# A change to a kernel

A Trainium2 kernel in Tile for eight cores. Each change is traced through the code before it is run; then its result is given, and at the end why.

## The inputs

From the reference program:

~~~python
kernel_name = 'mk_seq_postln_d1_jaxref_r8_1b7d3c'
_drawn_inputs = setup_float32
def setup_float32(seed: int=0):
    np.random.seed(seed)
    _w = jnp.asarray
    def _L0_attn_setup():
        import jax, jax.numpy as jnp
        import numpy as np
        H, P, N, DM = (32, 64, 64, 128)
        DI = H * P
        TH = H * (N // 2)
        DPROJ = 2 * DI + 2 * N + H + TH + H
        def _rms(x, w, eps=1e-05):
            return x * jax.lax.rsqrt(jnp.mean(x * x, -1, keepdims=True) + eps) * w
        key = jax.random.key(0)
        ks = jax.random.split(key, 5)
        return {'u': jax.random.normal(ks[0], (2, 256, DM), jnp.float32), 'in_proj_w': jax.random.normal(ks[1], (DPROJ, DM), jnp.float32) * (1.0 / np.sqrt(DM)), 'dt_bias': jax.random.normal(ks[2], (H,), jnp.float32), 'A_log': jnp.log(jax.random.uniform(ks[3], (H,), jnp.float32, 1.0, 16.0)), 'D': jnp.ones((H,), jnp.float32), 'B_norm_w': jnp.ones((N,), jnp.float32), 'C_norm_w': jnp.ones((N,), jnp.float32), 'B_bias': jnp.ones((H, N), jnp.float32), 'C_bias': jnp.ones((H, N), jnp.float32), 'norm_w': jnp.ones((DI,), jnp.float32), 'out_proj_w': jax.random.normal(ks[4], (DM, DI), jnp.float32) * (1.0 / np.sqrt(DI))}
    _L0_attn_in = _L0_attn_setup()
    def _L0_ffn_setup():
        import jax, jax.numpy as jnp
        import numpy as np
        TOP_K = 2
        CAP_FACTOR = 1.25
        MIN_CAPACITY = 4
        key = jax.random.key(0)
        k1, k2, k3, k4 = jax.random.split(key, 4)
        B, T, C, E = (8, 256, 128, 8)
        x = jax.random.normal(k1, (B, T, C), dtype=jnp.float32)
        w_g = jax.random.normal(k2, (E, C), dtype=jnp.float32) * 0.02
        c_fc = jax.random.normal(k3, (E, C, 4 * C), dtype=jnp.float32) * 0.02
        c_proj = jax.random.normal(k4, (E, 4 * C, C), dtype=jnp.float32) * 0.02
        return {'x': x, 'w_g': w_g, 'c_fc': c_fc, 'c_proj': c_proj}
    _L0_ffn_in = _L0_ffn_setup()
    _d = {'L0_attn_u': _L0_attn_in['u'], 'L0_attn_in_proj_w': _L0_attn_in['in_proj_w'], 'L0_attn_dt_bias': _L0_attn_in['dt_bias'], 'L0_attn_A_log': _L0_attn_in['A_log'], 'L0_attn_D': _L0_attn_in['D'], 'L0_attn_B_norm_w': _L0_attn_in['B_norm_w'], 'L0_attn_C_norm_w': _L0_attn_in['C_norm_w'], 'L0_attn_B_bias': _L0_attn_in['B_bias'], 'L0_attn_C_bias': _L0_attn_in['C_bias'], 'L0_attn_norm_w': _L0_attn_in['norm_w'], 'L0_attn_out_proj_w': _L0_attn_in['out_proj_w'], 'L0_ffn_w_g': _L0_ffn_in['w_g'], 'L0_ffn_c_fc': _L0_ffn_in['c_fc'], 'L0_ffn_c_proj': _L0_ffn_in['c_proj']}
    _x0 = _d['L0_attn_u']
    _d['L0_attn_u'] = jax.random.normal(jax.random.fold_in(jax.random.key(0), 1), (8, 256, 128), dtype=_x0.dtype)
    del _x0
    return _d
def setup_float32(seed=0):
    import zlib
    import numpy as np
    out = dict(_drawn_inputs(seed))
    spreads = {'L0_attn_D': (1.0, 0.6),
     'L0_attn_B_norm_w': (1.0, 0.6),
     'L0_attn_C_norm_w': (1.0, 0.6),
     'L0_attn_B_bias': (1.0, 0.6),
     'L0_attn_C_bias': (1.0, 0.6),
     'L0_attn_norm_w': (1.0, 0.2)}
    factors = {'L0_ffn_w_g': 3.229, 'L0_ffn_c_fc': 3.105, 'L0_ffn_c_proj': 2.85}
    for name, (base, spread) in spreads.items():
        noise = np.random.default_rng([zlib.crc32(name.encode()), seed]).standard_normal(out[name].shape)
        drawn = base * np.exp(spread * noise) if base else spread * noise
        out[name] = jnp.asarray(drawn.astype(out[name].dtype))
    for name, factor in factors.items():
        out[name] = (out[name] * factor).astype(out[name].dtype)
    return out
def setup_inputs():
    return {k: jnp.asarray(v).astype(jnp.bfloat16) for k, v in setup_float32(0).items()}
~~~

## The kernel

This version passes the check below.

~~~python
import numpy as np
import ml_dtypes
import concourse.bass as bass
import concourse.tile as tile
from concourse import mybir
BF = mybir.dt.bfloat16
F16 = mybir.dt.float16
F32 = mybir.dt.float32
F32R = mybir.dt.float32r
ACT = mybir.ActivationFunctionType
OP = mybir.AluOpType
AX = mybir.AxisListType
MAGIC = 12582912.0
INV2PI = float(np.float32(1.0 / (2.0 * np.pi)))
TWOPI = 6.2831845
CAP = 640.0
def input_shard_spec():
    return {"L0_attn_u": (("core_a", "core_b", "hbm"), None, None)}
def _constants():
    s = np.arange(128)[:, None]
    t = np.arange(128)[None, :]
    c = np.zeros((128, 6, 128), np.float32)
    c[:, 0] = s == t
    c[:, 1] = -(s == t).astype(np.float32)
    c[:, 2] = s <= t
    c[:, 3] = s < t
    c[:, 4] = np.where(s > t, -1e30, 0.0)
    c[:, 5, 0:32] = (s % 32) == np.arange(32)[None, :]
    h = np.arange(128)
    c[:, 5, 32:40] = (h[:, None] // 4) == np.arange(8)[None, :]
    c[:, 5, 40:44] = (h[:, None] % 4) == np.arange(4)[None, :]
    return c.reshape(128, 768).astype(ml_dtypes.bfloat16)
def kernel(tc, ins, outs):
    nc = tc.nc
    u = ins["L0_attn_u"]
    W = ins["L0_attn_in_proj_w"]
    out = outs[0]
    cst_d = nc.inline_tensor(_constants(), name="kcst")
    ltm = np.zeros((8, 8, 2, 2, 8), np.float32)
    low = (np.arange(8)[None, :] < np.arange(8)[:, None])[:, :, None]
    ltm[:, :, 0, 0] = ltm[:, :, 1, 1] = low
    ltm[:, :, 1, 0] = 1.0
    lt_d = nc.inline_tensor(ltm.reshape(8, 256), name="klt")
    pid = nc.sync.partition_id()
    from contextlib import ExitStack
    es = ExitStack()
    with es:
        es.enter_context(nc.allow_non_contiguous_dma(reason="small parameter layouts"))
        P = es.enter_context(tc.tile_pool(name="const", bufs=1))
        WK = es.enter_context(tc.tile_pool(name="work", bufs=2))
        RO = es.enter_context(tc.tile_pool(name="ropool", bufs=5))
        EP = es.enter_context(tc.tile_pool(name="epool", bufs=4))
        MP = es.enter_context(tc.tile_pool(name="mpool", bufs=3))
        PS = bass.MemoryType.PSUM
        pre = ExitStack()
        psP = pre.enter_context(tc.tile_pool(name="psP", bufs=3, space=PS))
        psQ = pre.enter_context(tc.tile_pool(name="psQ", bufs=1, space=PS))
        psD = pre.enter_context(tc.tile_pool(name="psD", bufs=2, space=PS))
        es.enter_context(tc.manual_schedule())
        def tP(): return psP.tile([128, 512], F32, name="tP", tag="P")
        def tD(): return psD.tile([128, 2, 512], F32, name="tD", tag="D")
        mm = nc.tensor.matmul
        V = nc.vector
        S = nc.scalar
        G = nc.gpsimd
        SY = nc.sync
        EXPSET = "natural_log_exp_and_others"
        SILUSET = "silu_and_others"
        S.preload_act_table_set(EXPSET)
        uT = P.tile([128, 256], BF, name="uT")
        wT = P.tile([128, 1216], BF, name="wT")
        un = P.tile([128, 2, 128], BF, name="un")
        cst = P.tile([128, 6, 128], BF, name="cst")
        SY.dma_start_transpose(out=wT[:], in_=W[4096:5312, :])
        SY.dma_start_transpose(out=uT[:], in_=u[0, :, :])
        SY.dma_start(out=un[:], in_=u[0, :, :].rearrange("(b p) d -> p b d", p=128))
        SY.dma_start(out=cst[:], in_=cst_d[:, :].rearrange("p (c f) -> p c f", c=6))
        dtb = P.tile([1, 32], BF, name="dtb")
        S.dma_start(out=dtb[:], in_=ins["L0_attn_dt_bias"][:].unsqueeze(0))
        prm = P.tile([32, 2], BF, name="prm")
        S.dma_start(out=prm[:, 0:1], in_=ins["L0_attn_A_log"][:].rearrange("(h o) -> h o", o=1))
        prow = P.tile([25, 128], BF, name="prow")
        bc32 = P.tile([32, 4, 32], BF, name="bc32")
        for k, nm in enumerate(("L0_attn_B_norm_w", "L0_attn_C_norm_w")):
            G.dma_start(out=prow[24:25, 64 * k:64 * k + 64], in_=ins[nm][:].unsqueeze(0))
        G.dma_start(out=bc32[:, 0:2, :], in_=ins["L0_attn_B_bias"][:, :].rearrange("h (c j) -> h c j", c=2))
        G.dma_start(out=bc32[:, 2:4, :], in_=ins["L0_attn_C_bias"][:, :].rearrange("h (c j) -> h c j", c=2))
        wxz = P.tile([128, 2, 2048], BF, name="wxz", tag="A8")
        wxT, wzT = wxz[:, 0], wxz[:, 1]
        SY.dma_start_transpose(out=wxT, in_=W[2048:4096, :])
        SY.dma_start_transpose(out=wzT, in_=W[0:2048, :])
        SY.dma_start(out=prow[16:24, :], in_=ins["L0_ffn_w_g"][:, :])
        SY.dma_start(out=prow[0:16, :], in_=ins["L0_attn_norm_w"][:].rearrange("(c p) -> c p", p=128))
        SY.dma_start(out=prm[:, 1:2], in_=ins["L0_attn_D"][:].rearrange("(h o) -> h o", o=1))
        woT = P.tile([128, 16, 128], BF, name="woT", tag="C4")
        SY.dma_start_transpose(out=woT[:], in_=ins["L0_attn_out_proj_w"][:, :])
        u2 = P.tile([128, 2, 128], BF, name="u2")
        lt = P.tile([128, 256], F32, name="lt", tag="av")
        cpj = P.tile([128, 32, 128], BF, name="cpj")
        I = cst[:, 0, :]
        NI = cst[:, 1, :]
        UT = cst[:, 2, :]
        UTS = cst[:, 3, :]
        NEG = cst[:, 4, :]
        onesb = P.tile([128, 256], BF, name="onesb")
        V.memset(onesb[:], 1.0)
        zerob = P.tile([128, 128], BF, name="zerob")
        V.memset(zerob[:], 0.0)
        onesf = P.tile([32, 256], F32, name="onesf")
        V.memset(onesf[:], 1.0)
        hpi = P.tile([128, 1], F32, name="hpi")
        V.memset(hpi[:], 1.5707963)
        cbias = P.tile([128, 1], F32, name="cbias")
        V.memset(cbias[:], 1e-5)
        arl = P.tile([128, 2, 8, 256], BF, name="arl")
        ones2 = float(np.array([0x3F803F80], np.uint32).view(np.float32)[0])
        G.memset(arl[:].rearrange("p k h t -> p (k h t)").bitcast(F32), ones2)
        xpad = P.tile([128, 2, 16, 3, 64], F32R, name="xpad")
        G.memset(xpad[:, :, :, 1, :].bitcast(F32), 0.0)
        om = P.tile([32, 257], F32, name="om")
        V.memset(om[:, 256:257], 0.0)
        irep = P.tile([128, 4, 4, 32], BF, name="irep")
        nih = P.tile([128, 128], F16, name="nih")
        G.tensor_copy(nih[:], NI)
        G.tensor_copy(irep[:], I.rearrange("p (c j) -> p c j", c=4).unsqueeze(2).to_broadcast([128, 4, 4, 32]))
        wBC = P.tile([128, 4, 4, 32], BF, name="wBC")
        V.tensor_copy(wBC[:], wT[:, 0:128].rearrange("p (c j) -> p c j", c=4).unsqueeze(2).to_broadcast([128, 4, 4, 32]))
        def warm(t, n):
            for _ in range(n):
                mm(t, lhsT=zerob[:], rhs=onesb[:].unsqueeze(1).to_broadcast([128, 2, 256]), start=True, stop=True)
        trig = P.tile([128, 8, 2, 256], F16, name="trig")
        xd = P.tile([128, 2, 2048], F16, name="xd")
        sz = P.tile([128, 16, 256], F32, name="sz")
        yw = P.tile([128, 16, 384], F32R, name="yw")
        angt, krt = {}, {}
        def ang(p):
            ps = angt[p] = tP()[:]
            for j in range(2):
                hg = 2 * p + j
                for w in range(2):
                    mm(ps[:, 256 * j:256 * j + 256], lhsT=wT[:, 160 + 128 * hg:288 + 128 * hg], rhs=cuh[:, w], start=(j + w == 0), stop=(w == 1), skip_group_check=True)
        def kround(p):
            kr = krt[p] = WK.tile([128, 512], F16, name="kr", tag="kr")
            V.tensor_scalar(kr[:], angt[p], MAGIC, MAGIC, op0=OP.add, op1=OP.subtract)
        def nk(p):
            for j in range(2):
                mm(angt[p][:, 256 * j:256 * j + 256], lhsT=nih[:], rhs=krt[p][:, 256 * j:256 * j + 256], start=False, stop=True, skip_group_check=True)
        def absf(p):
            V.tensor_scalar(angt[p].bitcast(mybir.dt.int32), angt[p].bitcast(mybir.dt.int32), 0x7FFFFFFF, None, op0=OP.bitwise_and)
        def sin(p):
            S.activation(trig[:, 2 * p:2 * p + 2, 0, :], angt[p].rearrange("p (j f) -> p j f", j=2), ACT.Sin, scale=TWOPI)
        def cos(p):
            S.activation(trig[:, 2 * p:2 * p + 2, 1, :], angt[p].rearrange("p (j f) -> p j f", j=2), ACT.Sin, scale=-TWOPI, bias=hpi[:])
        def xproj(t, b, k):
            mm(t, lhsT=uT[:, 128 * b:128 * b + 128], rhs=wxT[:, 512 * k:512 * k + 512], start=True, stop=True)
            return lambda: S.copy(xpad[:, b, 4 * k:4 * k + 4, 0:3:2, :], t.rearrange("p (a h f) -> p a h f", a=4, h=2))
        def xdmul0(lo, hi):
            G.tensor_tensor(xd[:, :, 128 * lo:128 * hi].rearrange("p b (a h f) -> p (b a) h f", h=2, f=64) if hi - lo == 1 else
                            xd[:, :, 128 * lo:128 * hi].rearrange("p b (a h f) -> p b a h f", h=2, f=64),
                            xpad[:, :, lo, 0:3:2, :].bitcast(F32) if hi - lo == 1 else xpad[:, :, lo:hi, 0:3:2, :].bitcast(F32),
                            dgT[:, :, 2 * lo:2 * hi].unsqueeze(3).to_broadcast([128, 2, 2, 64]) if hi - lo == 1 else
                            dgT[:, :, 2 * lo:2 * hi].rearrange("p b (a h) -> p b a h", h=2).unsqueeze(4).to_broadcast([128, 2, hi - lo, 2, 64]),
                            op=OP.mult)
        def xdmul(b, k):
            a = 4 * k
            G.tensor_tensor(xd[:, b, 128 * a:128 * a + 512].rearrange("p (a h f) -> p a h f", a=4, h=2),
                            xpad[:, b, a:a + 4, 0:3:2, :].bitcast(F32),
                            dgT[:, b, 2 * a:2 * a + 8].rearrange("p (a h) -> p a h", h=2).unsqueeze(3).to_broadcast([128, 4, 2, 64]),
                            op=OP.mult)
        def zproj(q):
            t = tD()
            for j in range(4):
                mm(t[:, j // 2, 256 * (j % 2):256 * (j % 2) + 256], lhsT=wzT[:, 128 * (4 * q + j):128 * (4 * q + j) + 128],
                   rhs=uT[:], start=True, stop=True)
            return lambda: S.activation(sz[:, 4 * q:4 * q + 4].rearrange("p (b a) f -> p b (a f)", b=2), t[:], ACT.Silu)
        def wo(k):
            G.tensor_tensor(yw[:, 4 * k:4 * k + 4, 0:128], woT[:, 4 * k:4 * k + 4, :],
                            nwp[:, 4 * k:4 * k + 4].unsqueeze(2).to_broadcast([128, 4, 128]), op=OP.mult)
        ros, bbs, pcs, qss = {}, {}, {}, {}
        def bias(hg, cs=(0, 1, 2, 3), on_act=False):
            if 0 in cs:
                bbs[hg] = MP.tile([128, 4, 256], F16, name="bb", tag="bb")
            bb = bbs[hg]
            for c in cs:
                if on_act:
                    S.activation(bb[:, c], bn[:, c], ACT.Identity, bias=bia[:, c, hg:hg + 1])
                else:
                    G.tensor_scalar(bb[:, c], bn[:, c], 1.0, bia[:, c, hg:hg + 1], op0=OP.mult, op1=OP.add)
        def rope_a(hg):
            pc = pcs[hg] = WK.tile([128, 4, 256], F16, name="pc", tag="pc")
            V.tensor_tensor(pc[:], bbs[hg][:], trig[:, hg, 1].unsqueeze(1).to_broadcast([128, 4, 256]), op=OP.mult)
        def qs_(hg):
            qs = qss[hg] = WK.tile([128, 4, 256], F16, name="qs", tag="qs")
            V.tensor_tensor(qs[:], bbs[hg][:], trig[:, hg, 0].unsqueeze(1).to_broadcast([128, 4, 256]), op=OP.mult)
        def ro_(hg, eng=G):
            qs = qss[hg]
            ro = ros[hg] = RO.tile([128, 4, 256], F16, name="ro", tag="ro")
            pc = pcs[hg]
            (G if 3 <= hg < 7 else V).tensor_tensor(ro[:, 0:4:2], pc[:, 0:4:2], qs[:, 1:4:2], op=OP.subtract)
            eng.tensor_tensor(ro[:, 1:4:2], qs[:, 0:4:2], pc[:, 1:4:2], op=OP.add)
        def rope_b(hg, eng=G):
            qs_(hg)
            ro_(hg, eng)
        warm(tP()[:], 9)
        psd = tP()
        mm(psd[0:32, 0:256], lhsT=wT[:, 128:160], rhs=uT[:], start=True, stop=False)
        mm(psd[0:32, 0:256], lhsT=dtb[:], rhs=onesb[0:1, :], start=False, stop=True)
        mm(psd[0:32, 256:512], lhsT=wT[:, 1184:1216], rhs=uT[:], start=True, stop=True)
        av = P.tile([32, 512], F32, name="av", tag="avv")
        prawt = tD()
        praw = [prawt[:, 0], prawt[:, 1]]
        for c in range(4):
            mm(praw[c // 2][:, 256 * (c % 2):256 * (c % 2) + 256],
               lhsT=wBC[:, c].rearrange("p g j -> p (g j)"), rhs=uT[:], start=True, stop=True)
        prf = P.tile([32, 3], F32, name="prf")
        S.activation(prf[:, 0:1], prm[:, 0:1], ACT.Exp)
        sq = P.tile([128, 4, 256], BF, name="sq")
        S.activation(av[:], psd[0:32, :], ACT.Abs)
        S.activation(sq[:, 0:2].rearrange("p b f -> p (b f)"), praw[0], ACT.Square)
        S.activation(av[:], av[:], ACT.Exp, scale=-1.0)
        S.activation(av[:], av[:], ACT.Ln, bias=1.0)
        S.activation(sq[:, 2:4].rearrange("p b f -> p (b f)"), praw[1], ACT.Square)
        xt = tD()
        ps = tP()
        mm(ps[:, 0:128], lhsT=un[:, 0, :], rhs=UT, start=True, stop=True)
        mm(ps[:, 128:256], lhsT=un[:, 0, :], rhs=onesb[:, 0:128], start=True, stop=False)
        mm(ps[:, 128:256], lhsT=un[:, 1, :], rhs=UT, start=False, stop=True)
        cuh = P.tile([128, 2, 256], F16, name="cuh")
        V.tensor_scalar(cuh[:, 0], ps[:, 0:256], INV2PI, None, op0=OP.mult)
        V.scalar_tensor_tensor(cuh[:, 1], ps[:, 0:256], INV2PI, cuh[:, 0], op0=OP.mult, op1=OP.subtract)
        pms = tP()
        ang(0)
        warm(xt[:, 0], 2)
        kround(0)
        lam = P.tile([32, 256], F32, name="lam")
        V.scalar_tensor_tensor(lam[:], psd[0:32, 256:512], 0.0, av[:, 256:512], op0=OP.min, op1=OP.subtract)
        dt = P.tile([32, 256], F32, name="dt")
        V.scalar_tensor_tensor(dt[:], psd[0:32, 0:256], 0.0, av[:, 0:256], op0=OP.max, op1=OP.add)
        S.activation(lam[:], lam[:], ACT.Exp)
        for k in range(2):
            for c in range(2):
                mm(pms[:, 256 * k:256 * k + 256], lhsT=onesb[:, 0:128], rhs=sq[:, 2 * k + c], start=(c == 0), stop=(c == 1))
        rst = P.tile([128, 2, 256], F32, name="rst")
        S.activation(rst[:].rearrange("p k f -> p (k f)"), pms[:], ACT.Ln, bias=cbias[:], scale=1.0 / 256.0)
        S.activation(rst[:], rst[:], ACT.Exp, scale=-0.5)
        la = P.tile([32, 256], F32, name="la")
        V.tensor_scalar(la[:], dt[:], prf[:, 0:1], -1.0, op0=OP.mult, op1=OP.mult)
        gam = P.tile([32, 256], F32, name="gam")
        V.tensor_tensor(gam[:], lam[:], dt[:], op=OP.mult)
        V.tensor_tensor(om[:, 0:256], dt[:], gam[:], op=OP.subtract)
        cc = P.tile([32, 256], F32, name="cc")
        V.scalar_tensor_tensor(cc[:], gam[:], 1e-18, om[:, 1:257], op0=OP.max, op1=OP.add)
        S.activation(cc[:], cc[:], ACT.Ln)
        cl = P.tile([32, 2, 256], F32, name="cl")
        V.tensor_tensor_scan(cl[:, 0], onesf[:], la[:], 0.0, op0=OP.mult, op1=OP.add)
        ang(1)
        ang(2)
        psm = psQ.tile([128, 512], F32, name="psm")
        psb = psm[:].bitcast(BF)
        nc.tensor.transpose(psb[:, 0:25], prow[:], I[0:25, 0:25])
        pT = P.tile([128, 25], BF, name="pT")
        V.tensor_copy(pT[:], psb[:, 0:25])
        x00 = xproj(xt[:, 0], 0, 0)
        x10 = xproj(xt[:, 1], 1, 0)
        nk(0)
        for c in range(4):
            mm(psm[:, 16 + c:17 + c], lhsT=irep[:, c].rearrange("p g j -> p (g j)"),
               rhs=pT[:, 24:25], start=True, stop=True)
        V.tensor_tensor(cl[:, 1], cc[:], cl[:, 0], op=OP.subtract)
        nwgf = P.tile([128, 25], F32, name="nwgf")
        V.tensor_copy(nwgf[:], pT[:])
        nwp, wgf = nwgf[:, 0:16], nwgf[:, 16:24]
        nwf = P.tile([128, 4], F32, name="nwf")
        V.tensor_copy(nwf[:], psm[:, 16:20])
        bn = P.tile([128, 4, 256], F16, name="bn")
        def bnorm(c):
            V.scalar_tensor_tensor(bn[:, c], praw[c // 2][:, 256 * (c % 2):256 * (c % 2) + 256],
                                   nwf[:, c:c + 1], rst[:, c // 2], op0=OP.mult, op1=OP.mult)
        bbc = P.tile([32, 64], F32, name="bbc")
        qc = P.tile([32, 1], F32, name="qc")
        V.scalar_tensor_tensor(bbc[:], bc32[:, 0:2, :].rearrange("h c j -> h (c j)"), 1.0,
                               bc32[:, 2:4, :].rearrange("h c j -> h (c j)"), op0=OP.mult, op1=OP.mult, accum_out=qc[:])
        bsel = P.tile([32, 4, 4, 32], BF, name="bsel")
        G.tensor_tensor(bsel[:], bc32[:].unsqueeze(2).to_broadcast([32, 4, 4, 32]),
                        cst[0:32, 5, 40:44].unsqueeze(1).unsqueeze(3).to_broadcast([32, 4, 4, 32]), op=OP.mult)
        identf = P.tile([128, 128], F32, name="identf")
        G.tensor_copy(identf[:], I)
        identh = P.tile([128, 128], F16, name="identh")
        G.tensor_copy(identh[:], I)
        spl = P.tile([32, 2, 3, 256], BF, name="spl")
        r1 = P.tile([32, 2, 256], F32, name="r1")
        for k in range(2):
            X = G
            X.tensor_copy(spl[:, k, 0], cl[:, k])
            X.tensor_tensor(r1[:, k], cl[:, k], spl[:, k, 0], op=OP.subtract)
            X.tensor_copy(spl[:, k, 1], r1[:, k])
            X.tensor_tensor(spl[:, k, 2], r1[:, k], spl[:, k, 1], op=OP.subtract)
        DR = es.enter_context(tc.tile_pool(name="dram", bufs=1, space=bass.MemoryType.DRAM))
        scr = [DR.tile([32, 3, 256], BF, name="scr%d" % k) for k in range(2)]
        for k in range(2):
            SY.dma_start(out=scr[k][:], in_=spl[:, k])
        for k in range(2):
            for g in range(4):
                SY.dma_start(out=arl[32 * g + 3 * k:32 * g + 3 * k + 3, 1 - k],
                             in_=scr[k][g:32:4].rearrange("h r t -> r h t"))
        AL, AR = arl[:, 0], arl[:, 1]
        S.preload_act_table_set(SILUSET)
        x00()
        x10()
        sin(0)
        for c in range(4):
            mm(psm[:, 32 + 8 * c:40 + 8 * c], lhsT=bsel[:, c].rearrange("p g j -> p (g j)"), rhs=cst[0:32, 5, 32:40], start=True, stop=True)
        bnorm(0)
        bia = P.tile([128, 4, 8], F32, name="bia")
        V.tensor_copy(bia[:].rearrange("p c h -> p (c h)"), psm[:, 32:64])
        bnorm(1)
        z0 = zproj(0)
        kround(1)
        nk(1)
        z0()
        bnorm(2)
        bnorm(3)
        absf(0)
        sin(1)
        cos(0)
        bias(0)
        kround(2)
        warm(psm[:], 3)
        z1 = zproj(1)
        nk(2)
        absf(1)
        z1()
        sin(2)
        xt = tD()
        xproj(xt[:, 0], 0, 1)
        xproj(xt[:, 1], 1, 1)
        def xcopy(b):
            V.tensor_copy(xpad[:, b, 4:8, 0:3:2, :], xt[:, b].rearrange("p (a h f) -> p a h f", a=4, h=2))
        xcopy(0)
        cos(1)
        ang(3)
        kround(3)
        xcopy(1)
        z2 = zproj(2)
        nk(3)
        absf(2)
        pbb = psm[:].bitcast(BF)
        nc.tensor.transpose(pbb[0:64, 128:160], bc32[:, 0:2, :].rearrange("h c j -> h (c j)"), I[0:32, 0:32])
        nc.tensor.transpose(pbb[0:64, 160:192], bc32[:, 2:4, :].rearrange("h c j -> h (c j)"), I[0:32, 0:32])
        bT = P.tile([64, 2, 32], BF, name="bT")
        V.tensor_copy(bT[:].rearrange("p a h -> p (a h)"), pbb[0:64, 128:192])
        bnS = P.tile([64, 3, 256], F16, name="bnS")
        for c in range(2):
            r = slice(32 * c, 32 * c + 32)
            G.tensor_copy(bnS[r, 0:2], bn[r, c:4:2])
        G.tensor_tensor(bnS[:, 2], bnS[:, 0], bnS[:, 1], op=OP.mult)
        z2()
        sin(3)
        cos(2)
        rope_a(0)
        bias(1)
        absf(3)
        qs_(0)
        ro_(0, V)
        z3 = zproj(3)
        pq = tP()
        for n, l in enumerate((bT[:, 1, :], bT[:, 0, :], onesb[0:64, 0:32])):
            mm(pq[0:32, 0:256], lhsT=l, rhs=bnS[:, n], start=(n == 0), stop=(n == 2))
        z3()
        cos(3)
        bias(2)
        V.tensor_copy(prf[:, 1:2], prm[:, 1:2])
        dg = P.tile([32, 256], F32, name="dg")
        V.scalar_tensor_tensor(dg[:], pq[0:32, 0:256], qc[:], om[:, 1:257], op0=OP.add, op1=OP.mult)
        V.tensor_scalar(dg[:], dg[:], -1.0, prf[:, 1:2], op0=OP.mult, op1=OP.add)
        warm(psm[:], 6)
        S.preload_act_table_set(EXPSET)
        pre.close()
        psS = es.enter_context(tc.tile_pool(name="psS", bufs=2, space=PS, reuse_waits="tile"))
        psA = es.enter_context(tc.tile_pool(name="psA", bufs=2, space=PS, reuse_waits="tile"))
        psY = es.enter_context(tc.tile_pool(name="psY", bufs=1, space=PS, reuse_waits="tile"))
        psC = es.enter_context(tc.tile_pool(name="psC", bufs=1, space=PS, reuse_waits="tile"))
        def tS(): return psS.tile([128, 2, 512], F32, name="tS", tag="S")
        def tA(): return psA.tile([128, 512], F32, name="tA", tag="A")
        def tY(): return psY.tile([128, 512], F32, name="tY", tag="Y")
        def tC(): return psC.tile([128, 512], F32, name="tC", tag="C")
        ets, sps, yos = {}, {}, {}
        def e_mms(n):
            hg = n // 2
            pas = [tA(), tA()]
            eas[n] = pas
            for lo, w in ((0, 256), (256, 128)):
                for j in range(2):
                    g = 2 * (n % 2) + j
                    r = slice(32 * g, 32 * g + 6)
                    a = 0 if lo == 0 else 128
                    mm(pas[j][:, lo:lo + w], lhsT=AL[r, hg, a:a + 128], rhs=AR[r, hg, a:256], start=(lo == 0), stop=False,
                       tile_position=(32 * g, 0), skip_group_check=True)
                yield
        def e_exp(n):
            pas = eas.pop(n)
            et = EP.tile([128, 2, 384], F32, name="et", tag="et")
            for j in range(2):
                mm(pas[j][:, 0:384].rearrange("p (a t) -> p a t", a=3)[:, 0:3:2, :], lhsT=I,
                   rhs=NEG.unsqueeze(1).to_broadcast([128, 2, 128]), start=False, stop=True, skip_group_check=True)
                S.activation(et[:, j], pas[j][:, 0:384], ACT.Exp)
            ets[n] = et
        def s_mms(n):
            ro = ros[n // 2]
            sp = sps[n] = tS()
            for a, lo in ((0, 0), (128, 256)):
                for c in range(2):
                    for j in range(2):
                        g = 2 * (n % 2) + j
                        r = slice(32 * g, 32 * g + 32)
                        mm(sp[:, j, lo:lo + 256 - a], lhsT=ro[r, c, a:a + 128], rhs=ro[r, 2 + c, a:256], start=(c == 0), stop=(c == 1),
                           tile_position=(32 * g, 0))
                    yield
        def earg(n):
            for _ in e_mms(n):
                pass
            e_exp(n)
        def score(n):
            for _ in s_mms(n):
                pass
        def both(ns, ne):
            s_, e_ = s_mms(ns), e_mms(ne)
            for _ in s_:
                next(e_, None)
            e_exp(ne)
        eas = {}
        mts = {}
        def mmul_v(n):
            mt = mts[n] = MP.tile([128, 2, 384], F32R, name="mt", tag="mt")
            V.tensor_tensor(mt[:], sps.pop(n)[:, :, 0:384], ets.pop(n)[:], op=OP.mult)
        def mmul_p(n):
            mt = mts.pop(n)
            yo = yos[n] = (tA if n in (14, 15) else tY)()[:, 0:256]
            for j in range(2):
                mm(yo, lhsT=xpad[:, 0, n, j:j + 2, :].rearrange("p a f -> p (a f)"), rhs=mt[:, j, 0:256], start=(j == 0), stop=False)
                mm(yo[:, 128:256], lhsT=xpad[:, 1, n, j:j + 2, :].rearrange("p a f -> p (a f)"), rhs=mt[:, j, 256:384], start=False, stop=False)
            for b in range(2):
                mm(yo[:, 128 * b:128 * b + 128], lhsT=xd[:, b, 128 * n:128 * n + 128], rhs=identh[:], start=False, stop=(b == 1))
        def gate(n):
            V.tensor_tensor(yw[:, n, 128:384].rearrange("p (i t) -> p i t", i=2), yos.pop(n).rearrange("p (t i) -> p i t", i=2),
                            sz[:, n, :].rearrange("p (t i) -> p i t", i=2), op=OP.mult)
        def og(n):
            v = yw[:, n, :].rearrange("p (a f) -> p a f", a=3)
            mm(acc[:, 0:256], lhsT=v[:, 1, :], rhs=yw[:, n, 0:256], start=False, stop=(n == 15), skip_group_check=True)
            mm(acc[:, 256:512], lhsT=v[:, 2, :], rhs=v[:, 0:3:2, :], start=False, stop=(n == 15), skip_group_check=True)
        score(0)
        earg(0)
        pdg = tY()
        for b in range(2):
            nc.tensor.transpose(pdg[:, 32 * b:32 * b + 32], dg[:, 128 * b:128 * b + 128], identf[0:32, 0:32])
        rope_a(1)
        dgT = P.tile([128, 2, 32], F32, name="dgT")
        V.tensor_copy(dgT[:].rearrange("p b h -> p (b h)"), pdg[:, 0:64])
        xdmul0(0, 1)
        mmul_v(0)
        def xhalf(k, b, tile, hot=0):
            t = tile()[:]
            warm(t, hot)
            mm(t, lhsT=uT[:, 128 * b:128 * b + 128], rhs=wxT[:, 512 * k:512 * k + 512], start=True, stop=True)
            S.copy(xpad[:, b, 4 * k:4 * k + 4, 0:3:2, :], t.rearrange("p (a h f) -> p a h f", a=4, h=2))
        rope_b(1, V)
        for lo in (1, 2, 3):
            xdmul0(lo, lo + 1)
        wo(0)
        xhalf(2, 0, tC, 1)
        xhalf(2, 1, tY, 1)
        earg(1)
        score(1)
        rope_a(2)
        bias(3, on_act=True)
        xdmul(0, 1)
        xdmul(1, 1)
        for n in range(10):
            mmul_p(n)
            if n < 2:
                earg(n + 2)
            if n == 0:
                acc = tC()
                mm(acc[:], lhsT=zerob[:], rhs=cuh[:].bitcast(BF), start=True, stop=False, skip_group_check=True)
            if n >= 2:
                both(n + 2, n + 3)
            else:
                score(n + 2)
            if n > 0:
                og(n - 1)
            if n == 1:
                earg(4)
            if n == 8:
                xhalf(3, 0, tA)
            mmul_v(n + 1)
            gate(n)
            hg = n // 2 + 2
            if n % 2 == 0:
                rope_b(hg)
                if hg + 2 < 8:
                    bias(hg + 2, (0, 1), True)
            else:
                rope_a(hg + 1)
                if hg + 2 < 8:
                    bias(hg + 2, (2, 3), True)
            if n in (3, 5, 9):
                xdmul(int(n == 5), 2 if n < 8 else 3)
            if n in (1, 7):
                wo({1: 1, 7: 2}[n])
            if n == 9:
                cfc = P.tile([128, 8, 512], BF, name="cfc", tag="A8")
                SY.dma_start(out=u2[:], in_=u[0, :, :].rearrange("(p i) d -> p i d", i=2))
                SY.dma_start(out=lt[:], in_=lt_d[bass.ds(pid, 1), :].to_broadcast([128, 256]))
                SY.dma_start(out=cfc[:], in_=ins["L0_ffn_c_fc"][:, :, :].rearrange("e c f -> c e f"))
                SY.dma_start(out=cpj[:], in_=ins["L0_ffn_c_proj"][:, :, :].rearrange("e (k p) d -> p (e k) d", p=128))
        mmul_p(10)
        xhalf(3, 1, tA)
        og(9)
        for _ in zip(s_mms(12), s_mms(13)):
            pass
        earg(13)
        mmul_v(11)
        gate(10)
        rope_b(7)
        xdmul(1, 3)
        wo(3)
        mmul_p(11)
        og(10)
        earg(14)
        score(14)
        mmul_v(12)
        gate(11)
        mmul_v(13)
        mmul_p(12)
        gate(12)
        earg(15)
        score(15)
        og(11)
        mmul_v(14)
        mmul_p(13)
        gate(13)
        og(12)
        mmul_v(15)
        mmul_p(14)
        gate(14)
        og(13)
        mmul_p(15)
        gate(15)
        og(14)
        og(15)
        x1 = P.tile([128, 2, 128], F32, name="x1")
        x1Tf = P.tile([128, 2, 128], F32, name="x1Tf")
        x1T = P.tile([128, 2, 128], F16, name="x1T")
        oh = P.tile([128, 2, 2, 8], BF, name="oh")
        pp = P.tile([128, 2, 2], F32, name="pp")
        jk = P.tile([128, 2, 128], F32, name="jk")
        ss = P.tile([128, 2], F32, name="ss")
        av4 = acc[:].rearrange("p (i a f) -> p i a f", i=2, a=2)
        for i in range(2):
            V.scalar_tensor_tensor(jk[:, i], av4[:, i, 1], 1.0, identf[:], op0=OP.mult, op1=OP.mult, accum_out=ss[:, i:i + 1])
        S.activation(ss[:], ss[:], ACT.Ln, bias=cbias[:], scale=1.0 / 2048.0)
        S.activation(ss[:], ss[:], ACT.Exp, scale=-0.5)
        rr = P.tile([128, 2, 128], F32, name="rr")
        for i in range(2):
            V.scalar_tensor_tensor(rr[:, i], av4[:, i, 0], ss[:, i:i + 1], u2[:, i, :], op0=OP.mult, op1=OP.add)
        def layernorm(src, dst, nm):
            st = P.tile([128, 2, 6], F32, name="st" + nm)
            mv = P.tile([128, 2, 2], F32, name="mv" + nm)
            rs = P.tile([128, 2], F32, name="rs" + nm)
            for i in range(2):
                V.bn_stats(st[:, i], src[:, i])
            for i in range(2):
                V.bn_aggr(mv[:, i], st[:, i])
            S.activation(rs[:], mv[:, :, 1], ACT.Ln, bias=cbias[:])
            S.activation(rs[:], rs[:], ACT.Exp, scale=-0.5)
            for i in range(2):
                V.tensor_scalar(dst[:, i], src[:, i], mv[:, i, 0:1], rs[:, i:i + 1], op0=OP.subtract, op1=OP.mult)
        warm(tS()[:, 0, :], 12)
        layernorm(rr, x1, "a")
        pt = tY()
        for i in range(2):
            nc.tensor.transpose(pt[:, 128 * i:128 * i + 128], x1[:, i, :], identf[:])
        pt2 = tA()
        for i in range(2):
            nc.tensor.transpose(pt2[:, 128 * i:128 * i + 128], x1[:, i, :], identf[:])
        S.copy(x1T[:].rearrange("p i t -> p (i t)"), pt[:, 0:256])
        V.tensor_copy(x1Tf[:].rearrange("p i t -> p (i t)"), pt2[:, 0:256])
        x1Tv = x1T[:].rearrange("p i t -> p (i t)")
        hss, pes = {}, {}
        def up(e):
            hs = hss[e] = RO.tile([128, 4, 256], F16, name="hs", tag="ro")
            ph = tS()
            for k in range(4):
                mm(ph[:, k // 2, 256 * (k % 2):256 * (k % 2) + 256], lhsT=cfc[:, e, 128 * k:128 * k + 128], rhs=x1Tv, start=True, stop=True)
            hr = WK.tile([128, 4, 256], F16, name="hr", tag="pc" if e % 2 else "qs")
            S.activation(hr[:].rearrange("p (a b) f -> p a (b f)", a=2), ph[:], ACT.Relu)
            return lambda: (G if e in (2, 4) else V).tensor_tensor(hs[:], hr[:], hr[:], op=OP.mult)
        def down(e):
            if e not in pes:
                t = {0: tA, 2: tA, 3: tA, 4: tY, 5: tY, 6: tA, 7: tC}[e]()
                if e < 6:
                    pes[e | 1] = t[:, 256:512]
                pes[e & 6 if e < 6 else e] = t[:, 0:256]
            for i in range(2):
                for k in range(4):
                    mm(pes[e][:, 128 * i:128 * i + 128], lhsT=hss[e][:, k, 128 * i:128 * i + 128], rhs=cpj[:, 4 * e + k, :], start=(k == 0), stop=(k == 3))
        def combine(e):
            for i in range(2):
                V.scalar_tensor_tensor(x1[:, i, :], pes[e][:, 128 * i:128 * i + 128], we[:, i, e:e + 1], x1[:, i, :], op0=OP.mult, op1=OP.add)
        sqs = {}
        sqs[0] = up(0)
        pl = tC()
        for i in range(2):
            mm(pl[:, 8 * i:8 * i + 8], lhsT=x1Tf[:, i, :], rhs=wgf, start=True, stop=True)
        sqs[1] = up(1)
        lg = pl[:, 0:16].rearrange("p (i e) -> p i e", i=2)
        m8 = P.tile([128, 2, 8], F32, name="m8")
        for i in range(2):
            V.max(m8[:, i], lg[:, i])
        for i in range(2):
            V.tensor_scalar(oh[:, i, 0, :], lg[:, i], m8[:, i, 0:1], None, op0=OP.is_equal)
        for i in range(2):
            V.scalar_tensor_tensor(oh[:, i, 1, :], lg[:, i], m8[:, i, 1:2], oh[:, i, 0, :], op0=OP.is_ge, op1=OP.subtract)
        sqs[0]()
        pr_ = tC()
        ohf = [oh[:, i].rearrange("p k e -> p (k e)") for i in range(2)]
        for i in range(2):
            mm(pr_[:, 48:64], lhsT=onesb[:, 0:128], rhs=oh[:, i, 0, :].unsqueeze(1).to_broadcast([128, 2, 8]), start=(i == 0), stop=(i == 1))
        for i in range(2):
            mm(pr_[:, 64:80], lhsT=onesb[:, 0:128], rhs=ohf[i], start=(i == 0), stop=(i == 1))
        mm(pr_[:, 16:32], lhsT=UTS, rhs=ohf[0], start=True, stop=False)
        mm(pr_[:, 16:32], lhsT=UTS, rhs=ohf[1], start=False, stop=True)
        mm(pr_[:, 32:48], lhsT=UTS, rhs=ohf[0], start=True, stop=False)
        mm(pr_[:, 32:48], lhsT=UTS, rhs=ohf[1], start=False, stop=False)
        mm(pr_[:, 32:48], lhsT=I, rhs=ohf[0], start=False, stop=True)
        cnt = P.tile([128, 32], F32, name="cnt")
        V.tensor_copy(cnt[:], pr_[:, 48:80])
        cnts = P.tile([128, 8, 32], F32, name="cnts")
        with tc.collective(replica_groups=[list(range(8))], shared_outs=[cnts[:]], sems=1) as co:
            (recv,) = co.sems
            inc = co.remote_dma_broadcast_einops(cnts[:], cnt[:], remote_sem=recv, repeat="R p f -> S p R f")
            co.wait_inc(recv, inc, acquire=[cnts[:]])
        sqs[1]()
        lrk = P.tile([128, 2, 16], F32, name="lrk")
        V.tensor_copy(lrk[:].rearrange("p i k -> p (i k)"), pr_[:, 16:48])
        e1 = P.tile([128, 3, 2], F32, name="e1")
        V.tensor_tensor(e1[:, 0], m8[:, :, 1], m8[:, :, 0], op=OP.subtract)
        cw = P.tile([128, 256], F32, name="cw")
        base = P.tile([128, 16], F32, name="base")
        wv = P.tile([128, 2, 2, 8], F32, name="wv")
        ohp = P.tile([128, 2, 2, 8], F32, name="ohp")
        we = P.tile([128, 2, 8], F32, name="we")
        def weights():
            V.tensor_tensor(cw[:], cnts[:].rearrange("p c k -> p (c k)"), lt[:], op=OP.mult)
            V.tensor_reduce(base[:].rearrange("p (k e) -> p k e", k=2), cw[:].rearrange("p (c k s e) -> p k e c s", c=8, k=2, s=2), axis=AX.XY, op=OP.add)
            V.tensor_tensor(lrk[:], lrk[:], base[:].unsqueeze(1).to_broadcast([128, 2, 16]), op=OP.add)
            V.scalar_tensor_tensor(wv[:].rearrange("p i k e -> p (i k e)"), lrk[:].rearrange("p i k -> p (i k)"), CAP,
                                   ohp[:].rearrange("p i k e -> p (i k e)"), op0=OP.is_lt, op1=OP.mult)
            V.tensor_tensor(we[:], wv[:, :, 0, :], wv[:, :, 1, :], op=OP.add)
        cts = EP.tile([128, 3, 2, 128], F32, name="cts", tag="et")
        csum = EP.tile([128, 3, 2, 128], F32, name="csum", tag="et")
        def scaled(e, k):
            for i in range(2):
                S.activation(cts[:, k, i, :], pes[e][:, 128 * i:128 * i + 128], ACT.Copy, scale=we[:, i, e:e + 1])
        sqs[2] = up(2)
        S.activation(e1[:, 1], e1[:, 0], ACT.Exp)
        sqs[2]()
        V.tensor_scalar(e1[:, 2], e1[:, 1], 1.0, None, op0=OP.add)
        V.reciprocal(pp[:, :, 0], e1[:, 2])
        V.tensor_tensor(pp[:, :, 1], pp[:, :, 0], e1[:, 1], op=OP.mult)
        V.tensor_tensor(ohp[:].rearrange("p i k e -> p (i k) e"), oh[:].rearrange("p i k e -> p (i k) e"),
                        pp[:].rearrange("p i k -> p (i k)").unsqueeze(2).to_broadcast([128, 4, 8]), op=OP.mult)
        weights()
        sqs[3] = up(3)
        down(0)
        sqs[4] = up(4)
        sqs[4]()
        down(1)
        sqs[3]()
        sqs[5] = up(5)
        sqs[6] = up(6)
        sqs[7] = up(7)
        sqs[5]()
        sqs[6]()
        combine(0)
        down(3)
        down(2)
        sqs[7]()
        down(5)
        down(4)
        scaled(2, 0)
        combine(1)
        down(6)
        down(7)
        scaled(5, 1)
        scaled(4, 2)
        combine(3)
        G.tensor_tensor(csum[:, 0], cts[:, 0], cts[:, 1], op=OP.add)
        G.tensor_tensor(csum[:, 1], csum[:, 0], cts[:, 2], op=OP.add)
        combine(6)
        combine(7)
        V.tensor_tensor(x1[:], x1[:], csum[:, 1], op=OP.add)
        ob = P.tile([128, 2, 128], BF, name="ob")
        layernorm(x1, ob, "b")
        every = [P.tile([128, 8, 256], BF, name="every%d" % h, tag=("C4", "A8")[h]) for h in range(2)]
        obf = ob[:].rearrange("p i d -> p (i d)")
        with tc.collective(replica_groups=[list(range(8))], shared_outs=[every[0][:], every[1][:]], sems=2) as co:
            for h in range(2):
                hp = slice(64 * h, 64 * h + 64)
                inc = co.remote_dma_broadcast_einops(every[h][hp], obf[hp], remote_sem=co.sems[h], repeat="R p f -> S p R f")
            for h in range(2):
                co.wait_inc(co.sems[h], inc, acquire=[every[h][:]])
        for h in range(2):
            (SY, S)[h].dma_start(out=out.rearrange("r (p i) d -> p r (i d)", i=2)[64 * h:64 * h + 64], in_=every[h][64 * h:64 * h + 64])
~~~

## The check

Each version is built for the chip and then run in the instruction-level simulator with its race detector on. The run must end, and the outputs must be finite and agree with the reference within bounds. A version can fail by a data race, a semaphore race, a deadlock, NaN or inf, wrong values, a read of memory that it has not written, or a refusal by the build. The simulator fills memory that was never written with NaN and refuses most reads of bytes that still belong to an earlier tile. Tile gives a tile its slot at its first write; tiles of one tag take their slots in the order in which the code first writes them, while other ready work may be reordered; a deadlock over slots is found when the kernel is built.

## Change 1, to the kernel above

~~~diff
--- before.py
+++ after.py
@@ -531,20 +531,20 @@
         mmul_v(12)
         gate(11)
         mmul_v(13)
+        mmul_v(14)
         mmul_p(12)
         gate(12)
         earg(15)
         score(15)
         og(11)
-        mmul_v(14)
+        mmul_v(15)
         mmul_p(13)
+        mmul_p(14)
         gate(13)
+        gate(14)
+        mmul_p(15)
         og(12)
-        mmul_v(15)
-        mmul_p(14)
-        gate(14)
         og(13)
-        mmul_p(15)
         gate(15)
         og(14)
         og(15)
@@ -594,13 +594,16 @@
                 mm(ph[:, k // 2, 256 * (k % 2):256 * (k % 2) + 256], lhsT=cfc[:, e, 128 * k:128 * k + 128], rhs=x1Tv, start=True, stop=True)
             hr = WK.tile([128, 4, 256], F16, name="hr", tag="pc" if e % 2 else "qs")
             S.activation(hr[:].rearrange("p (a b) f -> p a (b f)", a=2), ph[:], ACT.Relu)
-            return lambda: (G if e in (2, 4) else V).tensor_tensor(hs[:], hr[:], hr[:], op=OP.mult)
+            return lambda: (G if e in (1, 3) else V).tensor_tensor(hs[:], hr[:], hr[:], op=OP.mult)
         def down(e):
             if e not in pes:
-                t = {0: tA, 2: tA, 3: tA, 4: tY, 5: tY, 6: tA, 7: tC}[e]()
-                if e < 6:
-                    pes[e | 1] = t[:, 256:512]
-                pes[e & 6 if e < 6 else e] = t[:, 0:256]
+                t = {0: tA, 1: tA, 2: tA, 3: tY, 4: tY, 5: tC, 6: tS, 7: tS}[e]()
+                if e == 6:
+                    pes[6], pes[7] = t[:, 0, 0:256], t[:, 1, 0:256]
+                else:
+                    pes[e] = t[:, 0:256]
+                    if e in (0, 1, 3):
+                        pes[{0: 2, 1: 5, 3: 4}[e]] = t[:, 256:512]
             for i in range(2):
                 for k in range(4):
                     mm(pes[e][:, 128 * i:128 * i + 128], lhsT=hss[e][:, k, 128 * i:128 * i + 128], rhs=cpj[:, 4 * e + k, :], start=(k == 0), stop=(k == 3))
@@ -664,39 +667,39 @@
                 S.activation(cts[:, k, i, :], pes[e][:, 128 * i:128 * i + 128], ACT.Copy, scale=we[:, i, e:e + 1])
         sqs[2] = up(2)
         S.activation(e1[:, 1], e1[:, 0], ACT.Exp)
-        sqs[2]()
         V.tensor_scalar(e1[:, 2], e1[:, 1], 1.0, None, op0=OP.add)
         V.reciprocal(pp[:, :, 0], e1[:, 2])
         V.tensor_tensor(pp[:, :, 1], pp[:, :, 0], e1[:, 1], op=OP.mult)
         V.tensor_tensor(ohp[:].rearrange("p i k e -> p (i k) e"), oh[:].rearrange("p i k e -> p (i k) e"),
                         pp[:].rearrange("p i k -> p (i k)").unsqueeze(2).to_broadcast([128, 4, 8]), op=OP.mult)
+        sqs[2]()
+        down(0)
+        sqs[3] = up(3)
+        sqs[3]()
+        sqs[4] = up(4)
         weights()
-        sqs[3] = up(3)
-        down(0)
-        sqs[4] = up(4)
+        sqs[5] = up(5)
+        down(2)
         sqs[4]()
+        sqs[6] = up(6)
+        sqs[5]()
         down(1)
-        sqs[3]()
-        sqs[5] = up(5)
-        sqs[6] = up(6)
         sqs[7] = up(7)
-        sqs[5]()
+        down(4)
+        down(3)
+        combine(0)
         sqs[6]()
-        combine(0)
-        down(3)
-        down(2)
+        combine(2)
+        down(5)
         sqs[7]()
-        down(5)
-        down(4)
-        scaled(2, 0)
-        combine(1)
+        scaled(1, 0)
+        scaled(4, 1)
         down(6)
+        scaled(3, 2)
         down(7)
-        scaled(5, 1)
-        scaled(4, 2)
-        combine(3)
         G.tensor_tensor(csum[:, 0], cts[:, 0], cts[:, 1], op=OP.add)
         G.tensor_tensor(csum[:, 1], csum[:, 0], cts[:, 2], op=OP.add)
+        combine(5)
         combine(6)
         combine(7)
         V.tensor_tensor(x1[:], x1[:], csum[:, 1], op=OP.add)
~~~

### Trace

1. Hunks in order.
 - Hunk 1: moves `mmul_v(14)`, `mmul_v(15)`, `mmul_p(14)`, `gate(14)` and `mmul_p(15)` earlier. Touches tags "mt" (3 slots), "S" (2), "A" (2), "Y" (1).
 - Hunk 2: the squares of `up` go to GpSimd for e in (1, 3) instead of (2, 4).
 - Hunk 2, `down`: new tile table, `{0: tA, 1: tA, 2: tA, 3: tY, 4: tY, 5: tC, 6: tS, 7: tS}`; new pairings 0 with 2, 1 with 5, 3 with 4, and 6 with 7 in the two banks of one "S" tile.
 - Hunk 3: reorders `up`, the squares, `down`, `weights`, `combine` and `scaled`. Experts 1, 4, 3 now go through `cts`; 0, 2, 5, 6, 7 through `combine`.

2. Does the early `mmul_v(14)` find its operands and a slot? `earg(14)` and `score(14)` stand before it, so `sps[14]` and `ets[14]` exist. With three "mt" slots, tile 14 replaces tile 11, whose reader `mmul_p(11)` is earlier. `mmul_v(15)` follows `score(15)` and replaces tile 12, read by `mmul_p(12)`, also earlier. `score(15)` needs the "S" slot of 13, freed by `mmul_v(13)`, above it. No cycle here.

3. The "A" and "Y" tiles of the tail. `mmul_p(13)` takes "Y" after `gate(12)`. `mmul_p(14)` and `mmul_p(15)` use `tA if n in (14, 15)`, replacing the two tiles of `earg(15)`, whose readers are the `ACT.Exp` calls already issued. `gate(13)` and `gate(14)` follow their producers, and `og(12)` to `og(15)` still follow their gates, so the accumulation into `acc` keeps every term. The "Y" tile of 13 is released by `gate(13)`, before `pt = tY()`.

4. GpSimd legality for e = 1, 3: `tensor_tensor(hs[:], hr[:], hr[:])` has only SBUF operands in F16. The skill's page on PSUM forbids GpSimd only in PSUM. `sqs[1]()` stands after the collective in the text; the collective sends `cnt`, which VectorE copies from `pr_`, and neither depends on `hs[1]`. That can cost time but closes no cycle.

5. "ro" slots: eight `ro` tiles leave slots so that `hs` 0 to 4 take those of `ro` 3 to 7. The squares now run 0, 1, 2, 3, 4, 5, 6, 7. `hs` 5 needs the release of `hs` 0, by `down(0)`, issued earlier. `hs` 6 needs `down(2)`, which precedes `sqs[6]()`; `hs` 7 needs `down(1)`, earlier too. `hr` alternates "qs" and "pc": 4 needs square 0, 5 needs square 1, 6 needs square 2 and 7 needs square 3; all four squares stand before those `up` calls. "S" tiles for `ph` follow the Relu of two before. No blocked slot.

6. Now the `pes` dictionary by hand, in the new call order 0, 2, 1, 4, 3, 5, 6, 7.
 - `down(0)`: new tA; `pes[0] = t[:, 0:256]`, then `pes[2] = t[:, 256:512]`.
 - `down(2)`: `2 in pes`, uses the second half. Its `start=True` comes after group 0 has stopped, so clearing the bits of that bank harms no open group.
 - `down(1)`: new tA; `pes[1]` first half, `pes[5]` second half.
 - `down(4)`: is 4 in `pes`? Keys so far are 0, 2, 1, 5. It is not. So a "Y" tile, call it Y1, is made by `tY()`, and `pes[4] = Y1[:, 0:256]`. Since 4 is not in `(0, 1, 3)`, no partner is set. Sixteen half-tile matmul terms (2 × 4 per half of 128 columns, 8 in all) go to Y1 columns 0 to 255.

7. That count in step 6 is 2 × 4 = 8 matmuls in all, not sixteen. They cover Y1 columns 0 to 255 only.

8. `down(3)`: is 3 in `pes`? It is not. The code makes a second "Y" tile, Y2, sets `pes[3] = Y2[:, 0:256]`, and then `pes[{0: 2, 1: 5, 3: 4}[e]] = t[:, 256:512]` rebinds `pes[4]` to `Y2[:, 256:512]`. The eight matmuls of `down(3)` write only `pes[3]`, columns 0 to 255. Y1, with expert 4's result, loses its only name and has no reader.

9. Does anything later write `Y2[:, 256:512]`? `down(4)` is called once, already past. `down(5)` uses `pes[5]` in the tA tile; `down(6)` makes a tS tile and sets `pes[6], pes[7]`; `down(7)` uses it. No `tY()` follows. So the second half of Y2 is never written.

10. Who reads it? `scaled(4, 1)` runs after the rebinding and its body looks up `pes[e]` at the call: `S.activation(cts[:, k, i, :], pes[e][:, 128 * i:128 * i + 128], ACT.Copy, ...)`. It reads Y2 columns 256 to 511 on ScalarE. With "Y" at one slot, Y2 sits in Y1's bank after Y1's matmuls release it; those columns hold whatever earlier tile wrote there, such as the 512-column `xhalf(2, 1, tY, 1)` tile. The checker refuses this read of an earlier tile's bytes.

11. Can Y2 deadlock on Y1? Y1's only accessors are matmuls of `down(4)`, before `down(3)` on the same engine, so Y2 obtains its slot and the run goes on to the read.

12. Remaining places. `down(6)` needs an "S" slot, freed by the Relu of 6. `combine(5)` reads `pes[5]`, written by `down(5)`. `cts` and `csum` take old "et" slots whose readers are the early `mmul_v` calls. `weights()` precedes every reader of `we`. All eight experts are summed once by name.

13. Weighing: the slot moves and the engine changes hold. The one fault is certain on every schedule, since the Python call order fixes it: `down(4)` before `down(3)` makes `pes[4]` name an unwritten half tile. The first symptom expected is the refused read at `scaled(4, 1)`; NaN or wrong values would be the outcome only if that read were let through.

Verdict before the run: it reads memory that it has not written, or goes out of bounds (chance of passing: 3 in 100).

### Result

The version read memory that it had not written, or went out of bounds.

~~~text
concourse.bass_interp.WorkerFailure: Worker process crashed during simulation: 1 (exit code 1), 2 (exit code 1), 3 (exit code 1), 4 (exit code 1), 5 (exit code 1), 6 (exit code 1), 7 (exit code 1), 8 (exit code 1)
Worker 1 raised RuntimeError: Attempt to read data for psum tensor tY_1267 (id: 104) accessed memory that's potentially conflicting with
- tY_484 (line 385, id: 23)
(The other workers' errors are in this exception's `raised`, and on stderr.)
~~~

## Trying a fix

Step 8 found it: `tY_1267` is the tile made by `down(3)`, read by `scaled(4, 1)`; `tY_484`, line 385, is likely step 10's `xhalf` tile. The partner must belong to expert 4, called first. The other pairings match their call order. This keeps the new order.

~~~diff
--- before.py
+++ after.py
@@ -603,6 +603,6 @@
                 else:
                     pes[e] = t[:, 0:256]
-                    if e in (0, 1, 3):
-                        pes[{0: 2, 1: 5, 3: 4}[e]] = t[:, 256:512]
+                    if e in (0, 1, 4):
+                        pes[{0: 2, 1: 5, 4: 3}[e]] = t[:, 256:512]
             for i in range(2):
                 for k in range(4):
~~~

`down(4)` now makes the only late "Y" tile and names its second half for expert 3, so `down(3)` finds its key and `scaled(4, 1)` and `scaled(3, 2)` each read written columns. Expert 4's groups have stopped before expert 3's `start=True`. PSUM use falls by one tile. The remaining risk is a fault in the reordered slots that the first one hid; recounting "mt", "ro", "S" and "A" shows none. Chance of passing: 91 in 100.

The patched version passed the check.

The run confirms that the new call order passes the check once expert 4 registers expert 3; the patched version was not run on a chip. The patch cures the fault and gives up no part of the change. No other pairing needs mending. The forecast's "PSUM use falls by one tile" is false of space: one `tY()` call fewer is made, but "Y" keeps its one slot.

## Why change 1 failed

The rule comes from the code's own dictionary: whichever expert of a shared tile is called first must register the other. Before the change, the keys `e & 6` and `e | 1` named both halves whichever came first, so `down(3)` before `down(2)` and `down(5)` before `down(4)` were safe.

A chip would be harmed (not run): expert 4's sums have no reader, and stale PSUM contents scaled by expert 4's weight would be added to `x1` before the last layernorm instead.

The trace in hindsight. Steps 8 to 10 decided it. Step 6 holds false words: "Sixteen half-tile matmul terms"; the loops give 2 × 4 = 8, as step 7 already corrects. Its "2 × 4 per half of 128 columns" is false too: each half of 128 columns takes 4 matmuls. The recounts of the "mt", "qs"/"pc" and "S" slots agree with the code. The message confirms step 10: the read was refused. By the hunk's line numbers, the message's line is the shared `def tY()`, so matching it to step 10's `xhalf` tile remains likely. The patched version keeps the new call order, which supports steps 2 to 5 and 12 for the simulator. No second fault showed.

To carry over. When calls that lazily create and share a tile are reordered, replay the dictionary in the new call order: the first caller of each pair must register its partner, and no later call may rebind a name whose written result is still to be looked up.
